# A change to a kernel

A Trainium2 kernel in raw Bass. Each change is traced through the code before it is run; then its result is given, and at the end why.

## The inputs

From the reference program:

~~~python
kernel_name = 'mk_gnn_preln_d2_gnn_r32_1e99b1'
~~~

The reference program's inputs, by name, type and shape:

~~~text
x: float32 [50000, 128]
src: int32 [25000]
dst: int32 [25000]
L0_gnn_W0: float32 [128, 128]
L0_gnn_b0: float32 [128]
L0_gnn_cw0: float32 [4]
L0_gnn_cb0: float32 [1]
L0_gnn_a0: float32 [1]
L0_gnn_g0: float32 [128]
L0_gnn_be0: float32 [128]
L0_gnn_blank0: float32 [128]
L0_gnn_W1: float32 [128, 128]
L0_gnn_b1: float32 [128]
L0_gnn_cw1: float32 [4]
L0_gnn_cb1: float32 [1]
L0_gnn_a1: float32 [1]
L0_gnn_g1: float32 [128]
L0_gnn_be1: float32 [128]
L0_gnn_blank1: float32 [128]
L1_gnn_W_msg: float32 [128, 128]
L1_gnn_b_msg: float32 [128]
L1_gnn_W_ih: float32 [384, 128]
L1_gnn_W_hh: float32 [384, 128]
L1_gnn_b_ih: float32 [384]
L1_gnn_b_hh: float32 [384]
~~~

## The kernel

This version passes the check below. Parts that the changes do not touch are left out, as marked.

~~~python
from contextlib import ExitStack
import concourse.bass as bass
from concourse import mybir
F32 = mybir.dt.float32
BF16 = mybir.dt.bfloat16
I32 = mybir.dt.int32
ALU = mybir.AluOpType
ACT = mybir.ActivationFunctionType
AX = mybir.AxisListType
P = 128
N, D, E = 50000, 128, 25000
LO, HI = 128, 392
NPAD = LO * HI
EC = 196
EPAD = P * EC
EREM = E - (P - 1) * EC
RT = 8
NCH = NPAD // (P * RT)
LASTP = (N - (NCH - 1) * P * RT) // RT
EQ = EC // NCH
JG = 14
NG = EC // JG
JC = 7
NC = EC // JC
# ... lines 25 to 30 stand in the diff
SW = P + 1
IDW = D + 4
LNEPS = 1e-5
BNEPS = 1e-5
STEPS = 5
FAR = 1 << 20
class Steps:
    def __init__(self, eng, sem):
        self.eng, self.sem, self.base, self.n = eng, sem, 0, 0
    def mark(self, ins):
        ins.then_inc(self.sem, 1)
        self.n += 1
    def here(self):
        return self.base + self.n
    def wait(self):
        self.eng.wait_ge(self.sem, self.here())
def engine_loop(eng, trips, body, steps=None, per=0):
    if steps is None:
        with eng.Fori(0, trips) as k:
# ... lines 50 to 52 left out
    with eng.Fori(0, trips) as k:
# ... lines 54 to 57 left out
def chunk_loop(eng, body, n=NCH, steps=None, per=0, peel=2):
# ... lines 59 to 63 left out
    engine_loop(eng, (n - peel) // 2, both, steps, 2 * per)
    if n % 2:
        body(n - 1, 0, n // 2)
def two_halves(eng, first, second, half=EPAD // CW, tail=0):
    for c in range(3):
        first(c, c % 2, c // 2)
    def a(k):
        first(2 * k + 3, 1, k + 1)
        first(2 * k + 4, 0, k + 2)
    engine_loop(eng, half // 2 - 1, a)
# ... lines 74 to 77 left out
    engine_loop(eng, (half - tail) // 2, b)
# ... lines 79 to 82 left out
def table_rows(nc, st, pos, inner, tile):
    st.mark(nc.vector.tensor_scalar(inner, pos, P - 1, 2, ALU.bitwise_and, ALU.logical_shift_left))
    st.mark(nc.vector.tensor_scalar(tile, pos, 7, CW // P - 1, ALU.logical_shift_right, ALU.bitwise_and))
    st.wait()
    st.mark(nc.vector.tensor_tensor(inner, inner, tile, ALU.add))
    st.mark(nc.vector.tensor_scalar(pos, pos, 65536 - CW, None, ALU.bitwise_and))
    st.wait()
    st.mark(nc.vector.tensor_tensor(pos, pos, inner, ALU.add))
    st.wait()
def need(eng, sem, value):
    if not (isinstance(value, int) and value <= 0):
        eng.wait_ge(sem, value)
def build(nc, x, src, dst, conv, gru, out):
    ctx = ExitStack()
    early = ExitStack()
    def sb(name, shape, dt=F32, c=early):
        return c.enter_context(nc.sbuf_tensor(name, shape, dt))
    def pb(name, shape, dt=F32, c=ctx):
        return c.enter_context(nc.psum_tensor(name, shape, dt))
    def sem(name):
        return ctx.enter_context(nc.semaphore(name))
    in_stage = []
    def stage_sem(name):
        in_stage.append(nc.alloc_semaphore(name=name))
        return in_stage[-1]
# ... lines 108 to 118 left out
    node_tab = dram("node_tab", (NPAD, 2), I32)
    sort_tab = dram("sort_tab", (EPAD, 2), I32)
    with ctx:
# ... lines 122 to 130 left out
        edge_src = sb("edge_src", [P, EC + 3], I32)
# ... lines 132 to 136 left out
        src_at = sb("src_at", [P, EC], I32)
        dst_at = sb("dst_at", [P, EC], I32)
        occ = sb("occ", [P, EC])
        look = sb("look", [P, EC, 2], I32)
        pair = sb("pair", [P, EC, 2], I32)
        sort_at = sb("sort_at", [P, EC], I32)
        node_pos = sb("node_pos", [P, HI], I32)
        s_ld = sem("s1_load")
        s_ms = sem("s1_memset")
        s_io = sem("s1_iota")
        s_dv = sem("s1_dve")
        s_pe = sem("s1_pe")
# ... lines 149 to 157 left out
        with c1:
# ... lines 159 to 171 left out
            def _(sp):
                sp.wait_ge(s_ms, 2)
                m = (P - 1) * EC
                for t, s, o in ((edge_src, src, 0), (edge_dst, dst, 1)):
                    loads.append(sp.dma_start(t[0:P - 1, o:o + EC], s[0:m].rearrange("(p j) -> p j", j=EC)))
                    loads.append(sp.dma_start(t[P - 1:P, o:o + EREM], s[m:E].rearrange("(p j) -> p j", p=1)))
                    loads.append(sp.dma_start(t[0:P - 2, o + EC:o + EC + 3],
                                              s[EC:m].rearrange("(p j) -> p j", j=EC)[:, 0:3]))
                    loads.append(sp.dma_start(t[P - 2:P - 1, o + EC:o + EC + 3],
                                              s[m:m + 3].rearrange("(p j) -> p j", p=1)))
                loads.append(sp.dma_start(edge_dst[1:P, 0:1], dst[0:m].rearrange("(p j) -> p j", j=EC)[:, EC - 1:EC],
                                          allow_slow_non_contiguous=True))
                for i in range(2):
                    W, b, cw, cb, a, g, be, bl = conv[i]
                    loads.append(sp.dma_start(wt[i][:], W))
                    loads.append(sp.dma_start(blc[i][:], bl.rearrange("(p o) -> p o", o=1)))
                    for t, v in ((bb[i], b), (cwb[i], cw), (cbb[i], cb), (ab[i], a), (gb[i], g), (beb[i], be)):
                        loads.append(sp.dma_start(t[:], v.partition_broadcast(P)))
                for ins in loads:
                    ins.then_inc(s_ld, 16)
            NLOAD = 9 + 16
            @block.gpsimd
            def _(pool):
                nc.gpsimd.memset(edge_src[:], NPAD).then_inc(s_ms, 1)
                nc.gpsimd.memset(edge_dst[:], -1).then_inc(s_ms, 1)
                nc.gpsimd.iota(iw_i[:], [[1, HI]], base=0, channel_multiplier=0).then_inc(s_io, 1)
                nc.gpsimd.iota(ip_i[:], [[1, 1]], base=0, channel_multiplier=1).then_inc(s_io, 1)
# ... lines 199 to 259 left out
            def _(pe):
                pe.wait_ge(s_dv, 11)
                for i in range(2):
                    nc.tensor.matmul(pbl[i][:], blw[i][:], wt[i][:], start=True, stop=True).then_inc(s_pe, 1)
        s_fill = sem("s2_fill")
        s_xin = [sem("s2_x0"), sem("s2_x1")]
        s_xfree = [sem("s2_xf0"), sem("s2_xf1")]
        s_pad = sem("s2_pad")
        s_stat = sem("s2_stat")
        s_root = sem("s2_root")
        s_cols = sem("s2_cols")
        s_rows = sem("s2_rows")
        s_hout = [sem("s2_h0"), sem("s2_h1")]
        s_dv2 = sem("s2_dve")
        s_tick = sem("s2_tick")
        s_all = sem("s2_allsrc")
        s_dig = sem("s2_digits")
        s_stage = sem("s2_stage")
        s_low = sem("s2_low")
        s_hot = sem("s2_hot")
        s_hotT = sem("s2_hotT")
        s_hotc = sem("s2_hotc")
        s_cnt = sem("s2_cnt")
        s_run = sem("s2_run")
        s_look = sem("s2_look")
        s_red = sem("s2_red")
        cnt_lo = sb("cnt_lo", [P, EQ, HI])
        c2 = ExitStack()
        with c2:
# ... lines 289 to 293 left out
            cols = sb("ln_cols", [P, 2, 2, RT], F32, c2)
# ... lines 295 to 305 left out
            before = sb("before", [P, EC], F32, c2)
# ... lines 307 to 315 left out
            def _(sp):
                sp.wait_ge(s_pad, 1)
                sp.dma_start(allsrc[:, 0:E], src.partition_broadcast(P)).then_inc(s_all, 16)
                xf = x[0:(NCH - 1) * P * RT, :].rearrange("(c p t) f -> c p t f", p=P, t=RT)
                of = [o_tab[i].rearrange("(c p t) f -> c p (t f)", p=P, t=RT) for i in range(2)]
                def load(i, par, use):
                    sp.wait_ge(s_xfree[par], use + 1)
                    sp.dma_start(xb[par][:], xf[bass.ds(i, 1)].rearrange("c p t f -> (c p) t f")
                                 ).then_inc(s_xin[par], 16)
                    for q in range(2):
                        sp.dma_start(of[q][bass.ds(i, 1)].rearrange("c p n -> (c p) n"), filled[q][:]
                                     ).then_inc(s_fill, 16)
                chunk_loop(sp, load, NCH - 1)
                sp.wait_ge(s_xfree[0], NCH // 2 + 1)
                sp.wait_ge(s_pad, 2)
                sp.dma_start(xb[0][0:LASTP], x[(NCH - 1) * P * RT:N, :].rearrange("(p t) f -> p t f", t=RT)
                             ).then_inc(s_xin[0], 16)
                for q in range(2):
                    sp.dma_start(of[q][NCH - 1], filled[q][:]).then_inc(s_fill, 16)
                sp.wait_ge(s_fill, 16 * 2 * NCH)
            @block.gpsimd
            def _(pool):
                nc.gpsimd.memset(allsrc[:, E:EPAD], NPAD).then_inc(s_pad, 1)
                pool.wait_ge(s_dig, 1)
                pool.sem_inc(s_tick, 1)
                def chunk(i, par, use):
                    pool.wait_ge(s_red, EQ * i)
                    pool.sem_inc(s_tick, 1)
                    nc.gpsimd.tensor_copy(dig[:, par, :], hif[:, bass.ds(EQ * i, EQ)]).then_inc(s_stage, 1)
                    pool.wait_ge(s_stage, i + 1)
                    pool.sem_inc(s_tick, 1)
                    for q in range(EQ):
                        nc.gpsimd.tensor_scalar(hot_hi[:, par, q, :], iota_w[:], dig[:, par, q:q + 1], None,
                                                ALU.is_equal).then_inc(s_hot, 1)
                chunk_loop(pool, chunk, NCH - 1)
                pool.wait_ge(s_hot, EC - EQ)
                pool.wait_ge(s_xfree[0], NCH // 2 + 1)
                nc.gpsimd.memset(xb[0][96:P], 0.0).then_inc(s_pad, 1)
                pool.wait_ge(s_pad, 2)
                chunk(NCH - 1, 0, NCH // 2)
            @block.vector
            def _(dve):
# ... lines 358 to 370 left out
                dve.sem_inc(s_dig, 1)
                dve.sem_inc(s_run, 1)
                dve.sem_inc(s_red, EQ)
                dve.wait_ge(s_all, 16)
                def reduce(i, par):
                    for q in range(EQ):
                        dve.wait_ge(s_look, EQ * i + q + 1)
                        dve.wait_ge(s_red, EQ * i + q + EQ - 1)
                        nc.vector.tensor_tensor_reduce(
                            out=junk2[:, q % 2], in0=psL[q][:], in1=hot_hi[:, par, q, :], scale=1.0, scalar=0.0,
                            op0=ALU.mult, op1=ALU.add, accum_out=sums[:, 0, q:q + 1]).then_inc(s_red, 1)
                    dve.wait_ge(s_red, EQ * i + 2 * EQ)
                    st.mark(nc.vector.tensor_copy(before[:, bass.ds(EQ * i, EQ)], sums[:, 0, :]))
                def chunk(i, par, use):
# ... lines 385 to 400 left out
                    dve.sem_inc(s_tick, 1)
# ... lines 402 to 404 left out
                    dve.sem_inc(s_stat, 1)
# ... lines 406 to 414 left out
                    dve.sem_inc(s_cols, 1)
# ... lines 416 to 423 left out
            def _(pe):
# ... lines 425 to 434 left out
                def look_up(j, q):
                    pe.wait_ge(s_hotc, j + 1)
                    pe.wait_ge(s_red, j + 1)
                    nc.tensor.matmul(psL[q][:], hotT[:, q % 2, :], cnt_lo[:, q, :], start=True, stop=True
                                     ).then_inc(s_look, 1)
# ... lines 440 to 445 left out
            def _(act):
                for par in range(2):
                    act.sem_inc(s_xfree[par], 1)
# ... lines 449 to 454 left out
                def chunk(i, par, use):
# ... lines 456 to 468 left out
                    act.sem_inc(s_xfree[par], 1)
# ... lines 470 to 476 left out
        s_dv3 = sem("s3_dve")
        s_pe3 = sem("s3_pe")
        s_out3 = sem("s3_out")
        node_look = sb("node_look", [P, HI, 2], I32)
        pay0 = sb("pay0", [P, EC, 2], I32)
        c3 = ExitStack()
        with c3:
# ... lines 484 to 488 left out
            row_p = sb("row_p", [P, HI], I32, c3)
            row_t = sb("row_t", [P, HI], I32, c3)
            ps = [pb(f"ps3_{i}", [P, HI], F32, c3) for i in range(4)]
            block = c3.enter_context(nc.Block())
            @block.vector
            def _(dve):
                st = Steps(dve, s_dv3)
# ... lines 496 to 498 left out
                st.mark(nc.vector.memset(pay0[:, :, 1], -FAR))
                st.mark(nc.vector.tensor_scalar(late[:], iota_w[:], float(LO), iota_p[:, 0:1], ALU.mult, ALU.add))
                st.wait()
                dve.wait_ge(s_pe3, 4)
                for q in range(2):
                    st.mark(nc.vector.tensor_tensor_scan(upto_hi[:, q], ones_w[:], ps[2 * q][:], 0.0,
                                                         ALU.mult, ALU.add))
# ... lines 506 to 516 left out
                st.mark(nc.vector.tensor_tensor(rank[:, 1], rank[:, 1], has[:], ALU.mult))
# ... lines 518 to 520 left out
                st.mark(nc.vector.tensor_scalar(late[:], rank[:, 1], float(EPAD), float(-NPAD), ALU.is_ge, ALU.mult))
                st.wait()
                st.mark(nc.vector.tensor_scalar(rank[:, 1], rank[:, 1], float(EPAD), None, ALU.add))
# ... lines 524 to 530 left out
                table_rows(nc, st, node_pos[:], row_p[:], row_t[:])
            @block.tensor
            def _(pe):
                pe.wait_ge(s_dv3, 1)
                for q, m in enumerate((cnt_lo[:, 0], has[:])):
                    nc.tensor.matmul(ps[2 * q][:], ones[:], m, start=True, stop=True).then_inc(s_pe3, 1)
                    nc.tensor.matmul(ps[2 * q + 1][:], later[:], m, start=True, stop=True).then_inc(s_pe3, 1)
            @block.sync
            def _(sp):
                sp.wait_ge(s_dv3, 5)
                sp.dma_start(sort_tab.rearrange("(p j) w -> p j w", j=EC), pay0[:]).then_inc(s_out3, 16)
# ... lines 542 to 562 stand in the diff
            s_m0 = stage_sem(n + "landed_first")
            s_used = stage_sem(n + "pairs_done")
            s_halo = stage_sem(n + "halo")
            s_pairs = stage_sem(n + "pairs_moved")
# ... lines 567 to 574 left out
            c = ExitStack()
            with c:
# ... lines 577 to 581 left out
                V = [[sb(f"{n}V{i}{m}", [P, JC * D], F32, c) for m in range(4)] for i in range(2)]
                ob = [sb(f"{n}ob{i}", [P, JC, D], F32, c) for i in range(2)]
                cwi = [sb(f"{n}cwi{m}", [P, P], F32, c) for m in range(4)]
                HW = JC * D // 2
# ... lines 586 to 588 left out
                ms1 = psS[:, JC * D:JC * D + JC].bitcast(I32)
                ms2 = psL[:, JC * D:JC * D + JC].bitcast(I32)
                block = c.enter_context(nc.Block())
                @block.gpsimd
                def _(pool):
                    def gather(i):
# ... lines 595 to 597 left out
                        for q in range(JC):
                            j = JC * i + 3 + q
                            pool.indirect_dma_start(M[i % CR][:, 1 + q, :], None, h_tab[layer],
                                                    bass.IndirectOffsetOnAxis(ap=gat_src[:, j:j + 1], axis=0)
                                                    ).then_inc(s_m[i % CR], 16)
                    def scatter(i):
                        pool.wait_ge(s_o, i + 1)
                        for q in range(JC):
                            j = JC * i + q
                            pool.indirect_dma_start(o_tab[layer],
                                                    bass.IndirectOffsetOnAxis(ap=put_idx[:, j:j + 1], axis=0),
                                                    ob[i % 2][:, q, :], None, bounds_check=N - 1, oob_is_err=False
                                                    ).then_inc(s_sc[i % 2], 16)
                    for q in range(3):
                        pool.indirect_dma_start(M0[:, q, :], None, h_tab[layer],
                                                bass.IndirectOffsetOnAxis(ap=gat_src[:, q:q + 1], axis=0)
                                                ).then_inc(s_m0, 16)
                    for i in range(NC + 2):
                        if i < NC:
                            gather(i)
                        if i >= 2:
                            scatter(i - 2)
# ... lines 620 to 622 left out
                def _(act):
                    bl = blank_p[layer][:].unsqueeze(1)
# ... lines 625 to 652 left out
                    def rows(i):
# ... lines 654 to 656 left out
                        nc.scalar.activation(ob[i % 2][:].rearrange("p j f -> p (j f)").rearrange("p (h n) -> p h n", n=HW),
                                             psO[:, :, 0:HW], ACT.Identity, bias=cbb[layer][:, 0:1]).then_inc(s_o, 1)
# ... lines 659 to 667 left out
                def _(dve):
                    st = Steps(dve, s_dv)
                    tt = nc.vector.tensor_tensor
                    for m in range(4):
                        nc.vector.tensor_scalar(cwi[m][:], ident[:], cwb[layer][:, m:m + 1], None, ALU.mult
# ... lines 673 to 681 left out
                    def group(i):
# ... lines 683 to 715 left out
                        dve.sem_inc(s_srt, 1)
# ... lines 717 to 719 left out
                def _(pe):
                    pe.wait_ge(s_wt, 4)
                    for i in range(NC):
                        pe.wait_ge(s_srt, i + 1)
                        if i:
                            pe.wait_ge(s_o, i)
                        for h in range(2):
                            for m in range(4):
                                ins = nc.tensor.matmul(psO[:, h, 0:HW], cwi[m][:], V[i % 2][m][:, HW * h:HW * (h + 1)],
# ... lines 729 to 735 stand in the diff
            s_q = stage_sem(n + "q")
# ... lines 737 to 742 stand in the diff
                ob = [sb(f"{n}o{i}", [P, RT * D], F32, c) for i in range(SR)]
                sq = [sb(f"{n}q{i}", [P, RT * D], F32, c) for i in range(2)]
                tot = sb(n + "tot", [P, 2, D], F32, c)
# ... lines 746 to 749 left out
                block = c.enter_context(nc.Block())
                hv = h_tab[layer].rearrange("(c p t) f -> c p (t f)", p=P, t=RT)
                ov = o_tab[layer].rearrange("(c p t) f -> c p (t f)", p=P, t=RT)
                @block.sync
                def _(sp):
                    for i in range(NCH):
                        if i >= SR:
                            sp.wait_ge(s_pe, i - SR + 1)
                        sp.dma_start(hb[i % SR][:], hv[i]).then_inc(s_in[i % SR], 16)
# ... lines 759 to 765 stand in the diff
                    for i in range(NCH):
                        k = i % SR
                        dve.wait_ge(s_in[k], 32 * (i // SR + 1))
                        nc.vector.scalar_tensor_tensor(ob[k][:], hb[k][:], ab[layer][:, 0:1], ob[k][:],
                                                       ALU.mult, ALU.add).then_inc(s_u, 1)
# ... lines 771 to 775 left out
                    st.mark(nc.vector.tensor_scalar(tot[:], tot[:], 1.0 / N, None, ALU.mult))
                    st.wait()
                    st.mark(nc.vector.tensor_tensor(var[:], tot[:, 0, :], tot[:, 0, :], ALU.mult))
# ... lines 779 to 786 left out
                    st.mark(nc.vector.tensor_tensor(bn_s[layer][:], rt[:], gb[layer][:], ALU.mult))
                    st.wait()
                    st.mark(nc.vector.tensor_tensor(var[:], tot[:, 0, :], bn_s[layer][:], ALU.mult))
                    st.wait()
                    st.mark(nc.vector.tensor_tensor(bn_t[layer][:], beb[layer][:], var[:], ALU.subtract))
                    st.wait()
                @block.scalar
                def _(act):
                    for i in range(NCH):
                        act.wait_ge(s_u, i + 1)
                        if i >= 2:
                            act.wait_ge(s_pe, i - 1)
                        nc.scalar.activation(sq[i % 2][:], ob[i % SR][:], ACT.Square).then_inc(s_q, 1)
                    act.wait_ge(s_dv, 6)
                    nc.scalar.activation(rt[:], var[:], ACT.Sqrt, bias=epsc[:, 0:1]).then_inc(s_rt, 1)
                @block.tensor
                def _(pe):
                    for i in range(NCH):
                        w = ones_last if i == NCH - 1 else ones
                        for t, s, ps in ((ob[i % SR], s_u, psU), (sq[i % 2], s_q, psQ)):
                            pe.wait_ge(s, i + 1)
                            for q in range(2):
                                ins = nc.tensor.matmul(ps[:], w[:], t[:, 512 * q:512 * (q + 1)],
                                                       start=i == 0 and q == 0, stop=i == NCH - 1 and q == 1,
                                                       skip_group_check=True)
                        ins.then_inc(s_pe, 1)
# ... lines 813 to 829 stand in the diff
                def _(sp):
                    for i in range(NCH):
                        k = i % AR
                        if i >= AR:
                            sp.wait_ge(s_out[k], 16 * (i // AR))
                        sp.dma_start(hb[k][:], hv[i]).then_inc(s_in[k], 16)
# ... lines 836 to 842 stand in the diff
                        k = i % AR
                        act.wait_ge(s_in[k], 32 * (i // AR + 1))
                        if i >= 2:
                            act.wait_ge(s_r, i - 1)
                        nc.scalar.activation(ps[i % 2][:], ob[k][:], ACT.Copy).then_inc(s_o, 1)
                        if i:
                            act.wait_ge(s_r, i)
                            act.dma_start(wv[i - 1], ob[(i - 1) % AR][:]).then_inc(s_out[(i - 1) % AR], 16)
                    act.wait_ge(s_r, NCH)
                    act.dma_start(wv[NCH - 1], ob[(NCH - 1) % AR][:]).then_inc(s_out[(NCH - 1) % AR], 16)
                    for k in range(AR):
                        act.wait_ge(s_out[k], 16 * ((NCH - 1 - k) // AR + 1))
                @block.vector
                def _(dve):
# ... lines 857 to 863 stand in the diff
            retire()
        def apply1():
            s_in = [stage_sem(f"a1_in{i}") for i in range(AR)]
# ... lines 867 to 870 left out
            s_w = stage_sem("a1_w")
# ... lines 872 to 878 left out
            c = ExitStack()
            with c:
# ... lines 881 to 889 left out
                block = c.enter_context(nc.Block())
# ... lines 891 to 897 left out
                def _(sp):
                    for i in range(NCH):
                        k = i % AR
                        if i >= AR:
                            sp.wait_ge(s_x, i - AR + 1)
                        sp.dma_start(hb[k][:], hv[i]).then_inc(s_in[k], 16)
                        sp.dma_start(ob[k][:], ov[i]).then_inc(s_in[k], 16)
                        if i < NCH - 1:
                            sp.dma_start(xb[k][:], xv[i]).then_inc(s_in[k], 16)
                    sp.wait_ge(s_pad, 1)
                    sp.dma_start(xb[kl][:, 0:full, :], x[m:m + full * P, :].rearrange("(t p) f -> p t f", p=P)
                                 ).then_inc(s_in[kl], 16)
                    sp.dma_start(xb[kl][0:part, full, :], x[m + full * P:N, :]).then_inc(s_in[kl], 16)
                @block.scalar
                def _(act):
                    def root_of(i):
                        act.wait_ge(s_mv, RT * (i + 1))
                        if i >= 2:
                            act.wait_ge(s_rec, i - 1)
                        nc.scalar.activation(root[:, i % 2], mv[:, i % 2, :, 1], ACT.Sqrt, bias=epsc[:, 0:1]
                                             ).then_inc(s_root, 1)
                    for i in range(NCH):
                        k = i % AR
                        act.wait_ge(s_in[k], 48 * (i // AR + 1) + (16 if i == NCH - 1 else 0))
                        if i >= 2:
                            act.wait_ge(s_x, i - 1)
                        nc.scalar.activation(ps[i % 2][:], ob[k][:], ACT.Copy).then_inc(s_o, 1)
                        if i:
                            root_of(i - 1)
                    root_of(NCH - 1)
                @block.vector
                def _(dve):
                    st = Steps(dve, s_dv)
                    sc = bn_s[1][:].unsqueeze(1).to_broadcast([P, RT, D])
                    sh = bn_t[1][:].unsqueeze(1).to_broadcast([P, RT, D])
                    st.mark(nc.vector.tensor_scalar(number[:], iota_w[:, 0:RT], float(P), iota_p[:, 0:1],
                                                    ALU.mult, ALU.add))
# ... lines 935 to 937 left out
                    def columns(i):
# ... lines 939 to 942 left out
                        nc.vector.scalar_tensor_tensor(r[:, :, D + 2], mv[:, i % 2, :, 0], -1.0, r[:, :, D + 1],
                                                       ALU.mult, ALU.mult).then_inc(s_row, 1)
                    for i in range(NCH):
# ... lines 946 to 950 left out
                        nc.vector.tensor_copy(r[:, :, D].bitcast(I32), number[:]).then_inc(s_id, 1)
                        dve.wait_ge(s_o, i + 1)
                        normalise(nc, st, hb[k], ps[par], ab[1], sc, sh)
                        nc.vector.tensor_tensor(ps[par][:], ps[par][:], hb[k][:], ALU.add).then_inc(s_w, 1)
                        dve.wait_ge(s_id, 2 * i + 1)
                        nc.vector.tensor_scalar(number[:], number[:], float(P * RT), None, ALU.add).then_inc(s_id, 1)
                        dve.wait_ge(s_w, i + 1)
                        nc.vector.tensor_tensor(r[:, :, 0:D], ps[par][:], xb[k][:], ALU.add).then_inc(s_x, 1)
                        if i:
                            columns(i - 1)
# ... lines 961 to 969 left out
                    columns(NCH - 1)
                @block.gpsimd
                def _(pool):
                    for i in range(NCH):
                        if i == NCH - 2:
                            pool.wait_ge(s_x, NCH - AR)
                            nc.gpsimd.memset(xb[kl][:], 0.0).then_inc(s_pad, 1)
                        pool.wait_ge(s_row, i + 1)
                        pool.wait_ge(s_id, 2 * i + 1)
                        for t in range(RT):
                            j = RT * i + t
                            pool.indirect_dma_start(x2_tab,
                                                    bass.IndirectOffsetOnAxis(ap=node_pos[:, j:j + 1], axis=0),
                                                    rb[i % RR][:, t, :], None).then_inc(s_out[i % RR], 16)
                    for q in range(RR):
# ... lines 985 to 1022 stand in the diff
        wih = sb("wih", [P, 3 * D], F32, ctx)
        whh = sb("whh", [P, 3 * D], F32, ctx)
        wmsg = sb("wmsg", [P, D], F32, ctx)
# ... lines 1026 to 1029 left out
        agg = sb("agg", [P, EPAD + CW], F32, ctx)
        sorted_ = sb("sorted", [P, EC, 2], I32, ctx)
        base = sb("base", [1, EC], I32, ctx)
        lrank = sb("lrank", [P, EC], F32, ctx)
        srow = sb("srow", [P, EC], I32, ctx)
        HALF = NPAD // CW // 2
        TPC = CW // P
        TQ = EC // HALF
        ids = sb("ids", [P, 2, HALF, TPC], I32, ctx)
        x2v = x2_tab.rearrange("(c p t) w -> c p t w", p=P, t=TPC)
        htv = ht_tab.rearrange("f (c n) -> c f n", n=CW)
        msgv = [t.rearrange("(c p t) f -> c p (t f)", p=P, t=TPC) for t in msg_tab]
        s_w = stage_sem("i_w")
# ... lines 1043 to 1054 left out
        s_t, s_r, s_z, s_n = stage_sem("i_t"), stage_sem("i_r"), stage_sem("i_z"), stage_sem("i_n")
        s_d1, s_d2, s_h = stage_sem("i_d1"), stage_sem("i_d2"), stage_sem("i_h")
        s_dv = stage_sem("i_dve")
# ... lines 1058 to 1063 stand in the diff
            rb = [sb(f"i_r{i}", [P, 2, TPC, D], F32, c5) for i in range(2)]
            hT = [sb(f"i_hT{i}", [P, 2, CW], F32, c5) for i in range(2)]
            mb = [sb(f"i_m{i}", [P, 2, TPC, D], F32, c5) for i in range(2)]
            mb1 = [sb(f"i_next{i}", [P, TPC, D], F32, c5) for i in range(2)]
            hnew = [sb(f"i_hnew{i}", [P, CW], F32, c5) for i in range(2)]
# ... lines 1069 to 1074 stand in the diff
            psM = [pb(f"i_psM{i}", [P, TPC, D], F32, c5) for i in range(2)]
            psHN = pb("i_psHN", [P, CW], F32, c5)
            psR = pb("i_psR", [P, CW], F32, c5)
            psZ = pb("i_psZ", [P, CW], F32, c5)
            psM1 = pb("i_psNext", [P, TPC, D], F32, c5)
            block = c5.enter_context(nc.Block())
            x2h = x2_tab.rearrange("(h c p t) w -> c p h t w", h=2, p=P, t=TPC)
            msgh = msg_tab[0].rearrange("(h c p t) f -> c p h (t f)", h=2, p=P, t=TPC)
            @block.sync
            def _(sp):
                loads = [sp.dma_start(sorted_[:], sort_tab.rearrange("(p j) w -> p j w", j=EC)),
# ... lines 1086 to 1089 left out
                for ins in loads:
                    ins.then_inc(s_w, 16)
                def load(i):
                    if i >= XR:
                        sp.wait_ge(s_relu, TPC * (i - XR + 1))
                        sp.wait_ge(s_norm, TPC * (i - XR + 1))
# ... lines 1096 to 1116 left out
                for par in range(2):
                    for s in (s_hst, s_mst, s_nst, s_m1st):
                        sp.wait_ge(s[par], 16 * ((HALF + 1 - par) // 2))
# ... lines 1120 to 1126 stand in the diff
            def _(dve):
                st = Steps(dve, s_dv)
                def do(ins):
                    st.mark(ins)
                    st.wait()
                def messages(j):
                    for h in range(2):
# ... lines 1134 to 1136 left out
                        nc.vector.tensor_tensor(mb[j % 2][:, h], psM[h][:],
                                                bmsg[:].unsqueeze(1).to_broadcast([P, TPC, D]), ALU.add
                                                ).then_inc(s_me, 1)
                def hidden(j):
# ... lines 1141 to 1144 left out
                    nc.vector.scalar_tensor_tensor(ts[j % 2][:], psHN[:], bhh[:, 2:3], rs[j % 2][:], ALU.add, ALU.mult
                                                   ).then_inc(s_t, 1)
                def update(j):
# ... lines 1148 to 1153 left out
                    nc.vector.tensor_tensor(dsb[:], dsb[:], zs[j % 2][:], ALU.mult).then_inc(s_d2, 1)
# ... lines 1155 to 1159 left out
                def next_messages(j):
                    dve.wait_ge(s_pm1, j + 1)
                    if j >= 2:
                        dve.wait_ge(s_m1st[j % 2], 16 * (j // 2))
                    nc.vector.tensor_tensor(mb1[j % 2][:], psM1[:], bmsg[:].unsqueeze(1).to_broadcast([P, TPC, D]),
# ... lines 1165 to 1172 stand in the diff
                dve.sem_inc(s_srt, 1)
                dve.wait_ge(s_srt, 2)
                do(nc.vector.tensor_tensor(lrank[:], psM1[:].rearrange("p t f -> p (t f)")[:, 0:EC], rankf[:],
                                           ALU.subtract))
                dve.sem_inc(s_srt, 1)
                def rows(i):
                    dve.wait_ge(s_xin[i % XR], 16 * (i // XR + 1))
                    if i >= 2:
                        dve.wait_ge(s_tr, 2 * TPC * (i - 1))
                    for t in range(TPC):
                        r = xb[i % XR][:, 0, t, :]
                        nc.vector.tensor_scalar(rb[i % 2][:, 0, t, :], r[:, 0:D], r[:, D + 1:D + 2], r[:, D + 2:D + 3],
                                                ALU.mult, ALU.add).then_inc(s_norm, 1)
                for i in range(HALF + 3):
# ... lines 1187 to 1190 left out
                    if 2 <= i < HALF + 2:
                        update(i - 2)
                    if 1 <= i <= HALF:
# ... lines 1194 to 1199 stand in the diff
                    act.wait_ge(s_xin[i % XR], 16 * (i // XR + 1))
                    if i >= 2:
                        act.wait_ge(s_tr, 2 * TPC * (i - 1))
                    for t in range(TPC):
# ... lines 1204 to 1206 left out
                def states(j):
# ... lines 1208 to 1212 left out
                    for h in range(2):
                        act.wait_ge(s_tr, 2 * TPC * j + TPC * (h + 1))
# ... lines 1215 to 1237 left out
            def _(pe):
# ... lines 1239 to 1241 left out
                pe.wait_ge(s_w, 16 * 7)
                def transposes(i):
                    for h in range(2):
                        pe.wait_ge((s_norm, s_relu)[h], TPC * (i + 1))
                        if i:
                            pe.wait_ge(s_hT, 2 * i + h - 1)
                        for t in range(TPC):
                            nc.tensor.transpose(psT[h][:, t, :], rb[i % 2][:, h, t, :], ident[:]).then_inc(s_tr, 1)
                def messages(j):
                    for h in range(2):
# ... lines 1252 to 1254 left out
                        for t in range(TPC):
                            ins = nc.tensor.matmul(psM[h][:, t, :], hT[j % 2][:, h, P * t:P * (t + 1)], wmsg[:],
                                                   start=True, stop=True)
                        ins.then_inc(s_pm, 1)
# ... lines 1259 to 1268 left out
                def next_messages(j):
# ... lines 1270 to 1274 left out
                    for t in range(TPC):
                        ins = nc.tensor.matmul(psM1[:, t, :], hnew[j % 2][:, P * t:P * (t + 1)], wmsg[:],
                                               start=True, stop=True)
                    ins.then_inc(s_pm1, 1)
# ... lines 1279 to 1289 left out
        hst_n, mst_n, x2_n, count = [], [], [], [[0, 0, 0], [0, 0, 0]]
# ... lines 1291 to 1324 left out
        with c6:
# ... lines 1326 to 1350 left out
            def _(sp):
# ... lines 1352 to 1367 left out
                def staged(i):
                    b = job(FIN0, 0, i)
                    sp.wait_ge(s_mst[b % 2], 16 * mst_n[b])
                    if i >= 3:
                        sp.wait_ge(s_put[i % 3], 16 * TPC * (i // 3))
# ... lines 1373 to 1393 left out
                for par in range(2):
                    sp.wait_ge(s_hst[par], 16 * count[par][0])
                    sp.wait_ge(s_mst[par], 16 * count[par][1])
            @block.gpsimd
            def _(pool):
# ... lines 1399 to 1426 left out
                for i in range(3):
                    pool.wait_ge(s_put[i], 16 * TPC * ((HALF - 1 - i) // 3 + 1))
                for par in range(2):
                    pool.wait_ge(s_fin[par], 16 * TPC * sum(job(FIN1, 1, i) % 2 == par for i in range(HALF)))
            @block.tensor
            def _(pe):
                def finish(k):
# ... lines 1434 to 1436 left out
                    for t in range(TPC):
                        if last(k):
                            ins = nc.tensor.transpose(psM[:, t, :], hnew[k % 2][:, P * t:P * (t + 1)], ident[:])
                        else:
                            ins = nc.tensor.matmul(psM[:, t, :], hnew[k % 2][:, P * t:P * (t + 1)], wmsg[:],
                                                   start=True, stop=True)
                    ins.then_inc(s_pm, 1)
# ... lines 1444 to 1452 left out
                def state_part(k, g, ps):
                    edges = JOBS[k][1]
                    ins = nc.tensor.matmul(ps[:], whh[:, g * D:(g + 1) * D], hin[k % 2][:], start=True, stop=not edges)
                    if not edges:
                        ins.then_inc((s_pr, s_pz)[g], 1)
# ... lines 1458 to 1565 left out
            def _(dve):
                def ranks(g):
                    i = g % HALF
                    _, at = nc.values_load_multi_w_load_instructions(
# ... lines 1570 to 1572 left out
                def add(g, q, at):
# ... lines 1574 to 1576 left out
                    nc.vector.tensor_tensor(agg[:, bass.ds(at[q], SW)], psS[q // 2][:, q % 2, 0:SW],
                                            agg[:, bass.ds(at[q], SW)], ALU.add).then_inc(s_ev, 1)
                def evacuate(k):
                    dve.wait_ge(s_pm, k + 1)
                    if k >= 2:
                        s, h, i = JOBS[k - 2]
                        if h and s == FIN1:
                            dve.wait_ge(s_fin[k % 2], 16 * TPC * (i // 2 + 1))
# ... lines 1585 to 1592 left out
                def hidden(k):
# ... lines 1594 to 1596 left out
                    if not h:
                        nc.vector.scalar_tensor_tensor(psHN[k % 2][:], psHN[k % 2][:], bhh[:, 2:3], rs[k % 2][:],
                                                       ALU.add, ALU.mult).then_inc(s_t1, 1)
# ... lines 1600 to 1602 left out
                    nc.vector.scalar_tensor_tensor(ts[k % 2][:], psHN[k % 2][:], bhh[:, 2:3], rs[k % 2][:],
                                                   ALU.add, ALU.mult).then_inc(s_t1, 1)
# ... lines 1605 to 1607 left out
                def update(k, between=()):
# ... lines 1609 to 1618 left out
                    nc.vector.tensor_tensor(dsb[:], dsb[:], z[:], ALU.mult).then_inc(s_d2, 1)
# ... lines 1620 to 1627 left out
                for s in range(STEPS):
                    for i in range(HALF):
                        g = HALF * s + i - 3
                        at = ranks(g) if i >= 3 else None
# ... lines 1632 to 1649 left out
                    for i in range(HALF):
                        k = job(s, 1, i)
                        if i == 0:
                            at = ranks(HALF * s + HALF - 3)
# ... lines 1654 to 1658 left out
                            for g in (HALF * s + HALF - 2, HALF * s + HALF - 1):
                                at = ranks(g)
# ... lines 1661 to 1699 left out
~~~

## The check

Each version is built for the chip and then run in the instruction-level simulator with its race detector on. The run must end, and the outputs must be finite and agree with the reference within bounds. A version can fail by a data race, a semaphore race, a deadlock, NaN or inf, wrong values, a read of memory that it has not written, or a refusal by the build. The simulator fills memory that was never written with NaN and refuses most reads of bytes that still belong to an earlier tile. The race detector takes semaphore waits and drains, with what follows from them, as order. Queue order serves between TensorE's matmuls and transposes, except in the row-tile case below; on another engine it does not order a compute instruction's write after an earlier compute instruction's read, whatever the distance. It also counts as data races, when nothing orders them, two engines on one PSUM bank and 32-partition quadrant, reads included; two matmuls from different row tiles of one tiling mode into one bank and quadrant; and two Pool instructions in which different Q7 cores both read or both write the same 16 partitions, the cores being counted from each operand's start partition. A wait on an engine's compute instruction covers its earlier compute instructions. Most reads of SBUF or PSUM bytes last written under another tensor's name are refused, padding included.

## Change 1, to the kernel above

~~~diff
--- before.py
+++ after.py
@@ -25,6 +25,8 @@
 CR = 4
 CW = 512
 NACT = EPAD // CW
+LK0 = 120
+SO0 = 126
 SR = 4
 AR = 3
 RR = 4
@@ -542,21 +544,17 @@
                 sp.wait_ge(s_dv3, 22)
                 sp.dma_start(node_tab.rearrange("(p j) w -> p j w", j=HI), node_look[:]).then_inc(s_out3, 16)
                 sp.wait_ge(s_out3, 32)
-        def pool_columns(pool, name, table, idx, cols, scatter):
-            s_dma = [stage_sem(name + "_d0"), stage_sem(name + "_d1")]
-            for i in range(NG):
-                if i >= 2:
-                    pool.wait_ge(s_dma[i % 2], 16 * JG * (i // 2))
-                for j in range(JG * i, JG * (i + 1)):
-                    at = bass.IndirectOffsetOnAxis(ap=idx[:, j:j + 1], axis=0)
-                    if scatter:
-                        ins = pool.indirect_dma_start(table, at, cols[:, j, :], None, bounds_check=EPAD - 1,
-                                                      oob_is_err=False)
-                    else:
-                        ins = pool.indirect_dma_start(cols[:, j, :], None, table, at)
-                    ins.then_inc(s_dma[i % 2], 16)
-            for par in range(2):
-                pool.wait_ge(s_dma[par], 16 * JG * (NG // 2))
+        def pool_columns(pool, s_done, table, idx, cols, j0, j1, scatter):
+            for j in range(j0, j1):
+                if j >= j0 + 2 * JG and (j - j0) % JG == 0:
+                    pool.wait_ge(s_done, 16 * (j - j0 - JG))
+                at = bass.IndirectOffsetOnAxis(ap=idx[:, j:j + 1], axis=0)
+                if scatter:
+                    ins = pool.indirect_dma_start(table, at, cols[:, j, :], None, bounds_check=EPAD - 1,
+                                                  oob_is_err=False)
+                else:
+                    ins = pool.indirect_dma_start(cols[:, j, :], None, table, at)
+                ins.then_inc(s_done, 16)
         def convolve(layer):
             n = f"cv{layer}_"
             s_m = [stage_sem(f"{n}landed{i}") for i in range(CR)]
@@ -729,7 +727,7 @@
                                                        start=m == 0, stop=m == 3)
                         ins.then_inc(s_mix, 1)
             retire()
-        def statistics(layer, pool_work):
+        def statistics(layer, table, idx, cols, j0, j1, scatter):
             n = f"st{layer}_"
             s_in = [stage_sem(f"{n}in{i}") for i in range(SR)]
             s_u = stage_sem(n + "u")
@@ -737,6 +735,7 @@
             s_pe = stage_sem(n + "pe")
             s_dv = stage_sem(n + "dve")
             s_rt = stage_sem(n + "rt")
+            s_col = stage_sem(n + "columns")
             c = ExitStack()
             with c:
                 hb = [sb(f"{n}h{i}", [P, RT * D], F32, c) for i in range(SR)]
@@ -759,7 +758,8 @@
                         sp.dma_start(ob[i % SR][:], ov[i]).then_inc(s_in[i % SR], 16)
                 @block.gpsimd
                 def _(pool):
-                    pool_work(pool)
+                    pool_columns(pool, s_col, table, idx, cols, j0, j1, scatter)
+                    pool.wait_ge(s_col, 16 * (j1 - j0))
                 @block.vector
                 def _(dve):
                     st = Steps(dve, s_dv)
@@ -813,17 +813,26 @@
             retire()
         bn_s = [sb(f"bn_s{i}", [P, D]) for i in range(2)]
         bn_t = [sb(f"bn_t{i}", [P, D]) for i in range(2)]
-        def apply0(pool_work):
+        def apply0():
             s_in = [stage_sem(f"ap_in{i}") for i in range(AR)]
             s_out = [stage_sem(f"ap_out{i}") for i in range(AR)]
             s_o = stage_sem("ap_o")
             s_dv = stage_sem("ap_dve")
             s_r = stage_sem("ap_rows")
+            s_look = stage_sem("ap_look")
+            s_slot = stage_sem("ap_slot")
+            s_sort = stage_sem("ap_sort")
+            s_dv4 = stage_sem("ap_slots")
             c = ExitStack()
             with c:
                 hb = [sb(f"ap_h{i}", [P, RT, D], F32, c) for i in range(AR)]
                 ob = [sb(f"ap_o{i}", [P, RT, D], F32, c) for i in range(AR)]
                 ps = [pb(f"ap_ps{i}", [P, RT, D], F32, c) for i in range(2)]
+                pf = sb("pf", [P, EC], F32, c)
+                pi4 = sb("pi4", [P, EC], I32, c)
+                pj4 = sb("pj4", [P, EC], I32, c)
+                pg = sb("pg", [P, EC], F32, c)
+                ph = sb("ph", [P, EC], F32, c)
                 block = c.enter_context(nc.Block())
                 hv, ov, wv = (t.rearrange("(c p t) f -> c p t f", p=P, t=RT) for t in (h_tab[0], o_tab[0], h_tab[1]))
                 @block.sync
@@ -836,7 +845,10 @@
                         sp.dma_start(ob[k][:], ov[i]).then_inc(s_in[k], 16)
                 @block.gpsimd
                 def _(pool):
-                    pool_work(pool)
+                    pool_columns(pool, s_look, node_tab, src_at, look, LK0, EC, False)
+                    pool.wait_ge(s_slot, 1)
+                    pool_columns(pool, s_sort, sort_tab, sort_at, pair, 0, SO0, True)
+                    pool.wait_ge(s_sort, 16 * SO0)
                 @block.scalar
                 def _(act):
                     for i in range(NCH):
@@ -857,7 +869,29 @@
                     st = Steps(dve, s_dv)
                     sc = bn_s[0][:].unsqueeze(1).to_broadcast([P, RT, D])
                     sh = bn_t[0][:].unsqueeze(1).to_broadcast([P, RT, D])
+                    def slots():
+                        st4 = Steps(dve, s_dv4)
+                        def do(ins):
+                            st4.mark(ins)
+                            st4.wait()
+                        dve.wait_ge(s_look, 16 * (EC - LK0))
+                        do(nc.vector.tensor_copy(pf[:], look[:, :, 0]))
+                        do(nc.vector.tensor_tensor(pf[:], pf[:], occ[:], ALU.add))
+                        do(nc.vector.tensor_copy(pi4[:], pf[:]))
+                        do(nc.vector.tensor_scalar(pj4[:], pi4[:], P - 1, None, ALU.bitwise_and))
+                        do(nc.vector.tensor_copy(pg[:], pj4[:]))
+                        do(nc.vector.tensor_scalar(pj4[:], pi4[:], 7, None, ALU.logical_shift_right))
+                        do(nc.vector.tensor_copy(ph[:], pj4[:]))
+                        do(nc.vector.scalar_tensor_tensor(pf[:], pg[:], float(EC), ph[:], ALU.mult, ALU.add))
+                        do(nc.vector.tensor_copy(pg[:], edge_src[:, 0:EC]))
+                        do(nc.vector.tensor_scalar(pg[:], pg[:], float(NPAD), None, ALU.is_ge))
+                        do(nc.vector.scalar_tensor_tensor(sort_at[:], pg[:], float(FAR), pf[:], ALU.mult, ALU.add))
+                        do(nc.vector.tensor_copy(pair[:, :, 0], dst_at[:]))
+                        do(nc.vector.tensor_copy(pair[:, :, 1], look[:, :, 1]))
+                        dve.sem_inc(s_slot, 1)
                     for i in range(NCH):
+                        if i == NCH // 3:
+                            slots()
                         dve.wait_ge(s_o, i + 1)
                         normalise(nc, st, hb[i % AR], ps[i % 2], ab[0], sc, sh)
                         nc.vector.tensor_tensor(ob[i % AR][:], ps[i % 2][:], hb[i % AR][:], ALU.add).then_inc(s_r, 1)
@@ -985,38 +1019,10 @@
                         pool.wait_ge(s_out[q], 16 * RT * ((NCH - 1 - q) // RR + 1))
             retire()
         convolve(0)
-        statistics(0, lambda pool: pool_columns(pool, "lks", node_tab, src_at, look, False))
-        apply0(lambda pool: pool_columns(pool, "lkd", node_tab, dst_at, pair, False))
-        s_dv4 = sem("s4_dve")
-        c4 = ExitStack()
-        with c4:
-            pf = sb("pf", [P, EC], F32, c4)
-            pi4 = sb("pi4", [P, EC], I32, c4)
-            pj4 = sb("pj4", [P, EC], I32, c4)
-            pg = sb("pg", [P, EC], F32, c4)
-            ph = sb("ph", [P, EC], F32, c4)
-            block = c4.enter_context(nc.Block())
-            @block.vector
-            def _(dve):
-                st = Steps(dve, s_dv4)
-                def do(ins):
-                    st.mark(ins)
-                    st.wait()
-                do(nc.vector.tensor_copy(pf[:], look[:, :, 0]))
-                do(nc.vector.tensor_tensor(pf[:], pf[:], occ[:], ALU.add))
-                do(nc.vector.tensor_copy(pi4[:], pf[:]))
-                do(nc.vector.tensor_scalar(pj4[:], pi4[:], P - 1, None, ALU.bitwise_and))
-                do(nc.vector.tensor_copy(pg[:], pj4[:]))
-                do(nc.vector.tensor_scalar(pj4[:], pi4[:], 7, None, ALU.logical_shift_right))
-                do(nc.vector.tensor_copy(ph[:], pj4[:]))
-                do(nc.vector.scalar_tensor_tensor(pf[:], pg[:], float(EC), ph[:], ALU.mult, ALU.add))
-                do(nc.vector.tensor_copy(pg[:], edge_src[:, 0:EC]))
-                do(nc.vector.tensor_scalar(pg[:], pg[:], float(NPAD), None, ALU.is_ge))
-                do(nc.vector.scalar_tensor_tensor(sort_at[:], pg[:], float(FAR), pf[:], ALU.mult, ALU.add))
-                do(nc.vector.tensor_copy(pair[:, :, 0], pair[:, :, 1]))
-                do(nc.vector.tensor_copy(pair[:, :, 1], look[:, :, 1]))
+        statistics(0, node_tab, src_at, look, 0, LK0, False)
+        apply0()
         convolve(1)
-        statistics(1, lambda pool: pool_columns(pool, "srt", sort_tab, sort_at, pair, True))
+        statistics(1, sort_tab, sort_at, pair, SO0, EC, True)
         apply1()
         early.close()
         W_msg, b_msg, W_ih, W_hh, b_ih, b_hh = gru
@@ -1058,6 +1064,7 @@
         s_srt = stage_sem("i_sorted")
         s_pl = stage_sem("i_pool")
         s_id = stage_sem("i_ids")
+        s_found = stage_sem("i_found")
         c5 = ExitStack()
         with c5:
             xb = [sb(f"i_x{i}", [P, 2, TPC, IDW], F32, c5) for i in range(XR)]
@@ -1069,6 +1076,7 @@
             rs, zs, ns, ts = ([sb(f"i_{v}{i}", [P, CW], F32, c5) for i in range(2)] for v in ("rs", "zs", "ns", "ts"))
             dsb = sb("i_d", [P, CW], F32, c5)
             rankf = sb("i_rank", [P, EC], F32, c5)
+            found = sb("i_found", [P, EC, 2], I32, c5)
             row_p = sb("i_row_p", [P, EC], I32, c5)
             row_t = sb("i_row_t", [P, EC], I32, c5)
             psT = [pb(f"i_psT{i}", [P, TPC, P], F32, c5) for i in range(2)]
@@ -1120,7 +1128,12 @@
             @block.gpsimd
             def _(pool):
                 nc.gpsimd.memset(agg[:], 0.0).then_inc(s_pl, 1)
+                pool.wait_ge(s_w, 16 * 7)
                 for i in range(HALF):
+                    for j in range(TPC * i, TPC * (i + 1)):
+                        pool.indirect_dma_start(found[:, j, :], None, node_tab,
+                                                bass.IndirectOffsetOnAxis(ap=sorted_[:, j, 0:1], axis=0)
+                                                ).then_inc(s_found, 16)
                     pool.wait_ge(s_xin[i % XR], 16 * (i // XR + 1))
                     nc.gpsimd.tensor_copy(ids[:, :, i, :], xb[i % XR][:, :, :, D].bitcast(I32)).then_inc(s_id, 1)
             @block.vector
@@ -1165,8 +1178,6 @@
                                             ALU.add).then_inc(s_me1, 1)
                 dve.wait_ge(s_w, 16 * 7)
                 do(nc.vector.tensor_tensor(brz[:], bih[:, 0:2], bhh[:, 0:2], ALU.add))
-                do(nc.vector.tensor_copy(srow[:], sorted_[:, :, 0]))
-                table_rows(nc, st, srow[:], row_p[:], row_t[:])
                 do(nc.vector.tensor_copy(rankf[:], sorted_[:, :, 1]))
                 do(nc.vector.tensor_scalar(rankf[:], rankf[:], float(-EPAD), None, ALU.add))
                 do(nc.vector.tensor_copy(base[:], rankf[0:1, :]))
@@ -1194,6 +1205,9 @@
                         hidden(i - 1)
                     if i >= 3:
                         next_messages(i - 3)
+                dve.wait_ge(s_found, 16 * EC)
+                do(nc.vector.tensor_copy(srow[:], found[:, :, 1]))
+                table_rows(nc, st, srow[:], row_p[:], row_t[:])
             @block.scalar
             def _(act):
                 def rows(i):
~~~

### Trace

1. The hunks, in order.
 - Constants LK0 = 120 and SO0 = 126 are added.
 - `pool_columns` takes one semaphore `s_done` and a range j0..j1. Its two alternating semaphores and its closing waits go.
 - `statistics` gains the semaphore `s_col` and a column range. Pool issues that range and waits for its full count.
 - `apply0` gains `s_look`, `s_slot`, `s_sort`, `s_dv4`, five [P, EC] SBUF tiles, a gather of columns 120..195, a scatter of columns 0..125, and a DVE routine `slots()`.
 - The stage-4 block goes. `pair[:, :, 0]` now comes from `dst_at`. `statistics(1)` scatters columns 126..195.
 - The c5 block gains `s_found` and `found` [P, EC, 2]. Pool gathers from `node_tab` by `sorted_[:, j, 0:1]`, and DVE makes `srow` from `found` after its main loop instead of before.

2. Sizes. EC = 196, JG = 14, NPAD = 50176, EPAD = 25088, NCH = 50176 / 1024 = 49. HALF = 50176 / 512 / 2 = 49 and TPC = 4, so the new c5 gather covers 49 * 4 = 196 columns, exactly EC. The ranges 0..119 and 120..195 cover `look`; 0..125 and 126..195 cover the scatter. No column is missed or doubled.

3. The removed pacing: `pool.wait_ge(s_dma[i % 2], 16 * JG * (i // 2))`. At group i = 2, groups 0 and 1 have been issued, on different semaphores. Semaphore 0 has received only group 0's 14 DMAs, so at most 224 can arrive, and the wait asks for 224. At i = 4 it has received groups 0 and 2, at most 448, and 448 is asked. Each wait needs every increment issued on its semaphore so far, so only one set of increments can meet it.

4. The new pacing: `pool.wait_ge(s_done, 16 * (j - j0 - JG))` where `j >= j0 + 2 * JG and (j - j0) % JG == 0`. In `statistics(0)`, j0 = 0 and j1 = 120. At j = 28, DMAs 0..27 have been issued, all incrementing `s_col`, so up to 448 can arrive, while the wait asks 16 * 14 = 224. At j = 42 up to 672 can arrive against 448 asked, though 224 of them are known to have come. At j = 112 it is 1792 against 1568. Each wait leaves 14 whole DMAs' worth of slack.
 Can the 224 be made up of different increments? DMAs 0..13 may supply it, or parts of all 28, since nothing stands between columns 13 and 14. The Trainium skill's DMA page says that a DMA's 16 increments come from engines that finish independently, that with two DMAs in flight on one semaphore a later one's early completions can fill an earlier one's count, and that nothing orders DMAs across the engines. The wait can therefore be met by different sets of increments.

5. Does Pool queue order rescue it? All 28 are SWDGE DMAs from Pool. The skill says that descriptors on one queue of one engine start in order but are not thereby complete, and places the ordering in the full completion semaphore. Queue order does not fix which increments reach 224.
 Does any data depend on the wait? Each j writes its own `cols[:, j, :]` or distinct rows, and no slot is reused, so no bytes are at stake; the closing `pool.wait_ge(s_col, 16 * (j1 - j0))` is exact, 1920. So this is no data race. The check, however, names a wait that different increments can meet as a fault in itself, and this is one on every schedule the detector can consider.

6. The same pattern recurs. In `apply0`, j0 = 120: at j = 148 the wait asks 224 with 448 possible on `s_look`. For the scatter, j = 28 asks 224 of 448 on `s_sort`. In `statistics(1)`, j0 = 126: j = 154 asks 224 of 448. The printed ring semaphores around it do not have the shape: `dve.wait_ge(s_in[k], 32 * (i // SR + 1))` has its next load on slot k held behind `sp.wait_ge(s_pe, i - SR + 1)`, so only the needed increments are in flight.

7. `slots()` in `apply0`. At i = 16 DVE waits `s_look` >= 16 * 76 = 1216, the whole gather, so exact. Could it deadlock? Pool's gather waits only on its own DMAs and needs nothing from DVE; ACT and SP simply stall on `s_r` and `s_out`. Pool then waits `s_slot` 1, which DVE raises after the last `do`, whose `st4.wait()` covers the `pair` write. The chain ends, and there is no cycle.

8. Who writes what `slots()` reads? `look` columns 0..119 land before `statistics(0)` ends, by its full-count wait; 120..195 by the 1216 wait. `occ`, `edge_src` and `dst_at` are earlier persistent tiles, already read by the removed code or used as an index there. `pf`, `pi4`, `pj4`, `pg`, `ph` are each written before being read, with a mark and wait after each instruction. `pair` is written in both words before any scatter reads it. Its DVE operands are SBUF tensors starting at partition 0. Nothing fails here.

9. Scatter split. `convolve(1)` runs between the halves and its printed lines touch neither `sort_at` nor `pair`. The halves write by `sort_at` indices; FAR padding rows exceed `bounds_check=EPAD - 1` and are dropped. `sort_tab` is first read in c5, after the closing wait of `statistics(1)`.

10. c5 gather. Pool waits `s_w` 16 * 7 before reading `sorted_`, the same full count DVE uses. DVE waits `s_found` >= 16 * 196 = 3136, every increment ever issued on it, so that wait is exact. All `found` columns are written before `found[:, :, 1]` is read. `sorted_` word 0 is now a `dst_at` value for real edges, and a prefilled `pay0[:, :, 0]` value in unfilled slots; the line writing that word is left out, so whether it is a legal `node_tab` row is not decided here. Moving `table_rows` later leaves the `srow` write inside the block, before c6 opens.

11. Space. `apply0` adds 5 * 784 = 3920 bytes per partition, `found` 1568; the c5 total cannot be formed from the printed lines. The semaphore additions are few.

12. Weighing. The paced waits in `pool_columns` are met first, in `statistics(0)` at column 28, and are ambiguous by construction: one semaphore with two groups in flight. The unseen `pay0` word and c5 space are weaker doubts and come later or rest on unseen lines. The expected report is a semaphore race on `s_col`; the chief uncertainty is whether the detector honours Pool-queue completion as order.

Verdict before the run: it fails with a semaphore race (chance of passing: 19 in 100).

### Result

The version failed with a semaphore race.

~~~text
SemaphoreRace: Pool (I-4295) waits for semaphore $142 st0_columns >= 224, which can be met by Pool (I-4211) (incremented it to 16), Pool (I-4214) (incremented it to 32), Pool (I-4217) (incremented it to 48), Pool (I-4220) (incremented it to 64), Pool (I-4223) (incremented it to 80), Pool (I-4226) (incremented it to 96), Pool (I-4229) (incremented it to 112), Pool (I-4232) (incremented it to 128), Pool (I-4235) (incremented it to 144), Pool (I-4238) (incremented it to 160), Pool (I-4241) (incremented it to 176), Pool (I-4244) (incremented it to 192), Pool (I-4247) (incremented it to 208), Pool (I-4250) (incremented it to 224) and also by Pool (I-4253) (incremented it to 240), Pool (I-4256) (incremented it to 256), Pool (I-4259) (incremented it to 272), Pool (I-4262) (incremented it to 288), Pool (I-4265) (incremented it to 304), Pool (I-4268) (incremented it to 320), Pool (I-4271) (increm
~~~

## Trying a fix

Step 4 found it: `st0_columns` is `s_col`, 224 is column 28's wait, and the listed increments, cut off after 272, run past 224. A wait must need everything issued, as step 3's did. The shared line in `pool_columns` mends every use in step 6.

~~~diff
--- before.py
+++ after.py
@@ -547,6 +547,6 @@
         def pool_columns(pool, s_done, table, idx, cols, j0, j1, scatter):
             for j in range(j0, j1):
-                if j >= j0 + 2 * JG and (j - j0) % JG == 0:
-                    pool.wait_ge(s_done, 16 * (j - j0 - JG))
+                if j > j0 and (j - j0) % (2 * JG) == 0:
+                    pool.wait_ge(s_done, 16 * (j - j0))
                 at = bass.IndirectOffsetOnAxis(ap=idx[:, j:j + 1], axis=0)
                 if scatter:
~~~

At column j0 + 28 the wait asks 448 of 448 issued, and each later one again asks the full count; later increments are ordered after it. At most 28 DMAs stay in flight, and the closing waits keep their totals. No semaphore, tile or cycle is added. What remains is what the race hid: whether the `pay0` prefill is a legal `node_tab` row, and whether `found` fits in c5. Both are likely sound. Chance of passing: 82 in 100.

The patched version passed the check.

The run confirms that the race is gone at every use of `pool_columns`; it was not run on a chip. The printed list of increments is cut off after 320, not after 272; it runs past 224 either way. The patch adds more order than needed: Pool drains every 28 columns, so every second group of 14 no longer overlaps with the group after it. "A wait must need everything issued" is too strong: uncounted increments ordered after the counted ones are safe. "What remains is what the race hid" fails for `found`: space was settled by the build.

## Why change 1 failed

The rule is the check's own: where DMAs share a semaphore, a DMA's increment that a wait does not count must be ordered after the wait, or after the DMA increments that it counts. Its ground is the Trainium skill's DMA page, on DMAs in flight that share a semaphore. Before the change, the two alternating semaphores kept the next group's increments off the one waited on.

On a chip the wait could pass early, but each column has its own `cols[:, j, :]` and the closing wait asks the full total, so no data depends on it. Only pacing loosens. Whether that could overfill the Pool queue's descriptor space, which the skill names as a cause of hangs, is not run.

The trace in hindsight. The verdict before the run was right, and step 4 decided it. Step 6 holds for `s_in[k]`: SP issues both the `hb` and the `ob` load of a trip after the `s_pe` wait, by which both loads of the slot's earlier trip have been consumed. The result settles the doubt left in step 12: Pool queue order did not serve as completion order. Step 10 left the `pay0` word open on left-out lines, and step 11 the c5 space; the patched version touches neither and passed, so neither was a fault under this check.

To carry over. When a change merges alternating DMA semaphores into one, compare each intermediate wait with the total already issued on that semaphore: if more has been issued than the wait asks, and nothing orders the surplus after the increments it counts, different increments can meet it.
